# A change to a kernel

A Trainium2 kernel in Tile for eight cores. Each change is traced through the code before it is run; then its result is given, and at the end why.

## The inputs

From the reference program:

~~~python
kernel_name = 'mk_perceiver_d1_seqx_r4_85c551'
~~~

The reference program's inputs, by name, type and shape, before any split over the cores:

~~~text
x: bfloat16 [64, 32, 256]
ctx_1024: bfloat16 [64, 257, 256]
L0_xattn_Wq: bfloat16 [256, 256]
L0_xattn_bq: bfloat16 [256]
L0_xattn_Wk: bfloat16 [256, 256]
L0_xattn_bk: bfloat16 [256]
L0_xattn_Wv: bfloat16 [256, 256]
L0_xattn_bv: bfloat16 [256]
L0_attn_Wq: bfloat16 [256, 256]
L0_attn_bq: bfloat16 [256]
L0_attn_Wk: bfloat16 [256, 256]
L0_attn_bk: bfloat16 [256]
L0_attn_Wv: bfloat16 [256, 256]
L0_attn_bv: bfloat16 [256]
L0_attn_Wo: bfloat16 [256, 256]
L0_attn_bo: bfloat16 [256]
L0_ffn_gate_W: bfloat16 [256, 8]
L0_ffn_W1: bfloat16 [8, 256, 512]
L0_ffn_b1: bfloat16 [8, 512]
L0_ffn_W2: bfloat16 [8, 512, 256]
L0_ffn_b2: bfloat16 [8, 256]
~~~

## The kernel

This version passes the check below.

~~~python
import numpy as np
import ml_dtypes
from concourse import mybir
BF = mybir.dt.bfloat16
F32 = mybir.dt.float32
ALU = mybir.AluOpType
ACT = mybir.ActivationFunctionType
AX = mybir.AxisListType
ET = mybir.EngineType
def input_shard_spec():
    s = (("core_a", "core_b", "hbm"), None, None)
    return {"x": s, "ctx_1024": s}
def _consts():
    ident = np.eye(128, dtype=np.float32)
    p = np.arange(128)
    causal = np.where(np.arange(32)[None, :] <= (p % 32)[:, None], 0.0, -1e30)
    cmask = np.tile(causal, (1, 4))
    bmask = (p[:, None] // 32 == np.arange(4)[None, :]).astype(np.float32)
    om = (p[:, None] // 32 == np.arange(64)[None, :] // 16).astype(np.float32)
    bf = np.concatenate([ident, cmask, bmask, om], axis=1).astype(ml_dtypes.bfloat16)
    par = ((p % 32) // 16)
    t = np.arange(32, dtype=np.float64)[None, :]
    i = (p % 8).astype(np.float64)[:, None]
    th = t * np.power(10000.0, -2.0 * i / 16.0)
    c = np.cos(th) + np.sin(th)
    even = (par == 0).astype(np.float64)[:, None]
    f32 = np.concatenate([c * 0.25, c * even, c * (1.0 - even), bmask], axis=1).astype(np.float32)
    return bf, f32
TWEAK = {}
class Sched:
    LAT = 0.17
    BIAS = 0.08
    TICK = 3.413
    T0 = 1.57
    def __init__(self, rings, tweak):
        self.tweak = tweak
        self.eng = {}
        self.rings = {k: [0.0] * n for k, n in rings.items()}
        self.keys = {}
        self.chains = []
        self.cols = {}
        self.serial = 0
    def pe_dur(self, st, d):
        k = int((st - self.T0) // self.TICK)
        if self.cols.get(k - 1, 0) < 3060:
            f = 0.833
        elif self.cols.get(k - 2, 0) < 3060:
            f = 0.417
        else:
            f = 0.513
        return d * f / 0.513
    def add(self, prio, gen, t0=0.0, parent=""):
        code = gen.gi_code
        loc = [gen.gi_frame.f_locals[k] for k in code.co_varnames[:code.co_argcount]]
        nm = parent + code.co_name + "".join(str(v) for v in loc if isinstance(v, (int, str)))
        self.serial += 1
        self.chains.append([prio, self.serial, gen, t0, gen.send(None), nm, 0])
    def place(self, req, now):
        ready = max([now] + list(req[3])) if len(req) > 3 and req[3] is not None else now
        if isinstance(req[1], tuple):
            opts = [(max(ready, self.eng.get(e, 0.0)), d, e) for e, d in req[1]]
            return min(opts, key=lambda o: o[0] + o[1])
        return max(ready, self.eng.get(req[1], 0.0)), req[2], req[1]
    def run(self):
        while self.chains:
            best = None
            for c in self.chains:
                prio, n, gen, now, req, nm, cnt = c
                kind = req[0]
                if kind in ("op", "alloc"):
                    prio = prio + self.tweak.get((nm, cnt), 0.0)
                if kind == "op":
                    st = self.place(req, now)[0] + self.BIAS * prio
                elif kind == "alloc":
                    names = req[1] if isinstance(req[1], tuple) else (req[1],)
                    free = [f for nm in names for f in self.rings[nm] if f is not None]
                    if not free:
                        continue
                    st = max(now, min(free)) - 1e-6 + self.BIAS * prio
                elif kind == "wait":
                    if req[1] not in self.keys:
                        continue
                    st = now - 1e-6
                else:
                    st = now - 1e-6
                if best is None or (st, prio, n) < best[0]:
                    best = ((st, prio, n), c)
            assert best is not None, "schedule deadlock"
            c = best[1]
            prio, n, gen, now, req, nm, cnt = c
            kind = req[0]
            val = None
            if kind in ("op", "alloc"):
                c[6] += 1
            if kind == "op":
                st, d, e = self.place(req, now)
                if e == "pe":
                    n = d * 1000 / 0.513
                    d = self.pe_dur(st, d)
                    a, b = (st - self.T0) / self.TICK, (st + d - self.T0) / self.TICK
                    for k in range(int(a // 1), int(b // 1) + 1):
                        self.cols[k] = self.cols.get(k, 0) + n * (min(b, k + 1) - max(a, k)) / (b - a)
                self.eng[e] = st + d
                t = st + d + self.LAT
                val = (t, e) if isinstance(req[1], tuple) else t
                if len(req) <= 4 or not req[4]:
                    c[3] = t
            elif kind == "alloc":
                names = req[1] if isinstance(req[1], tuple) else (req[1],)
                f, k, i = min((max(f, now), k, (f, i)) for k, nm in enumerate(names) for i, f in enumerate(self.rings[nm]) if f is not None)
                i = i[1]
                c[3] = f
                self.rings[names[k]][i] = None
                val = (names[k], i) if isinstance(req[1], tuple) else i
            elif kind == "free":
                self.rings[req[1]][req[2]] = req[3] if len(req) > 3 else now
            elif kind == "wait":
                c[3] = max(now, self.keys[req[1]])
            elif kind == "spawn":
                self.add(c[0] if req[2] is None else req[2], req[1], now, nm + ".")
            elif kind == "set":
                self.keys[req[1]] = req[2] if len(req) > 2 else now
            try:
                c[4] = gen.send(val)
            except StopIteration:
                self.chains.remove(c)
def kernel(tc, ins, outs):
    nc = tc.nc
    out = outs[0]
    cbf_np, cf32_np = _consts()
    cbf_d = nc.inline_tensor(cbf_np, name="cbf")
    cf32_d = nc.inline_tensor(cf32_np, name="cf32")
    pe, dve, act, pool, sp = nc.tensor, nc.vector, nc.scalar, nc.gpsimd, nc.sync
    x, ctx = ins["x"], ins["ctx_1024"]
    BANK = 2048
    NHS = 4
    S = Sched({"s2": 2, "b1": 4, "hs": NHS}, TWEAK)
    with tc.sbuf_pool(name="w", bufs=1) as wp, tc.psum_pool(name="ps", bufs=1) as ps, \
            tc.manual_schedule(engines={ET.PE, ET.DVE, ET.Activation, ET.Pool, ET.SP}):
        cnt = [0]
        def W(shape, dt, name):
            cnt[0] += 1
            nm = "%s_%d" % (name, cnt[0])
            return wp.tile(shape, dt, name=nm, tag=nm)
        def bank(i, dt=F32, n=1):
            shape = [128, 512] if dt == F32 else [128, 1024]
            if n > 1:
                shape = [128, n, 512]
            cnt[0] += 1
            nm = "ps%d_%d" % (i, cnt[0])
            return ps.tile(shape, dt, name=nm, tag=nm, offset=i * BANK)
        def b1(i, dt=F32):
            return bank(4 + i, dt)
        def s2(i):
            return bank(2 * i, F32, 2)
        wz = W([128, 512], BF, "wz")
        clast = W([128, 2, 256], BF, "clast")
        pm = [W([128, 128], BF, "pm%d" % g) for g in range(2)]
        b2 = W([128, 256], BF, "b2")
        cwp = [W([128, 128], BF, "cwp%d" % g) for g in range(2)]
        eps = W([128, 1], F32, "eps")
        warm = W([128, 1], F32, "warm")
        dve.memset(eps[:], 1e-5)
        dve.memset(wz[:], 0.0)
        dve.memset(clast[:], 0.0)
        dve.memset(b2[:], 0.0)
        for g in range(2):
            dve.memset(pm[g][:], 0.0)
        for g in range(2):
            dve.memset(cwp[g][:], 0.0)
        act.preload_act_table_set("natural_log_exp_and_others")
        S.eng["dve"] = 1.5
        S.eng["act"] = 1.9
        S.eng["pe"] = 0.6
        qs_, t_sw, dmas = {"sp": [], "act": []}, [0.505], []
        def dma(o, i, key, mb, eng=None):
            if eng is pool:
                pool.dma_start(out=o, in_=i)
                t_sw[0] += 0.505
                S.eng["pool"] = t_sw[0]
                dmas.append((t_sw[0] + 0.7, len(dmas), mb, key))
            else:
                (eng or sp).dma_start(out=o, in_=i)
                qs_["act" if eng is act else "sp"].append((0.38, 0.0, 0.63, mb, key))
        def dma_t(o, i, key, mb):
            sp.dma_start_transpose(out=o, in_=i)
            qs_["sp"].append((0.54, 0.65, 0.65, mb, key))
        def wload(key, eng=None):
            t = W([128, 2, 256], BF, key)
            dma(t[:], ins[key].rearrange("(c p) f -> p c f", p=128), key, 0.131, eng)
            return t
        def load_bc(key):
            t = W([128, 256], BF, key)
            dma(t[:], ins[key][:].partition_broadcast(128), key, 0.065, pool)
            return t
        rows = W([40, 128], BF, "rows")
        dve.memset(rows[0:2, :], 0.0)
        gw = W([128, 2, 8], BF, "gw")
        cn = [W([128, 4, 2, 256], BF, "cn%d" % g) for g in range(2)]
        def load_ctx(g, h, eng=None):
            b0 = 4 * g + 2 * h
            dma(cn[g][:, 2 * h:2 * h + 2].rearrange("p b c d -> p b (c d)"), ctx[b0:b0 + 2, 0:256, :].rearrange("b (p c) d -> p b (c d)", c=2), "ctx%d%d" % (g, h), 0.262, eng)
        def load_row(o, key, n):
            dma(rows[o:o + n, :], ins[key].rearrange("(c p) -> c p", p=128), "r" + key, 0.0, pool)
        xs = W([128, 2, 256], BF, "xs")
        cbf = W([128, 324], BF, "cbfs")
        cf = W([128, 100], F32, "cfs")
        ident, cmask, bmask, onesbd = cbf[:, 0:128], cbf[:, 128:256], cbf[:, 256:260], cbf[:, 260:324]
        maskh = cf[:, 96:100]
        cflat = ctx.rearrange("b k d -> (b k) d")
        ctxT = [W([128, 2, 1040], BF, "ctxT%d" % g) for g in range(2)]
        wvxT = W([128, 2, 256], BF, "wvxT")
        wvT = W([128, 2, 256], BF, "wvT")
        woT = W([128, 2, 256], BF, "woT")
        def ctx_tr(g, c):
            r0 = 0 if g == 0 else 1016
            dma_t(ctxT[g][:, c, :], cflat[r0:r0 + 1040, c * 128:(c + 1) * 128], "ctxT%d%d" % (g, c), 0.3)
        rowq = W([2, 128], BF, "rowq")
        dma(rowq[:], ins["L0_xattn_bq"].rearrange("(c p) -> c p", p=128), "rowq", 0.0, pool)
        load_row(2, "L0_attn_bv", 2)
        load_row(36, "L0_attn_bq", 2)
        load_row(38, "L0_attn_bk", 2)
        dma(rows[4:36, :], ins["L0_ffn_b1"].rearrange("e (c p) -> (e c) p", p=128), "rows", 0.01, pool)
        dma(xs[:], x.rearrange("(g b) t d -> (b t) g d", g=2), "x", 0.12)
        wqx = wload("L0_xattn_Wq")
        wkx = wload("L0_xattn_Wk")
        dma(cbf[:], cbf_d[:, :], "cbf", 0.083, act)
        ctx_tr(0, 0)
        ctx_tr(0, 1)
        load_ctx(0, 0)
        load_ctx(0, 1)
        dma(clast[0:4, :, :], ctx[:, 256, :].rearrange("(g b) d -> b g d", g=2), "clast", 0.01)
        wvx = wload("L0_xattn_Wv")
        bvx = load_bc("L0_xattn_bv")
        ctx_tr(1, 0)
        ctx_tr(1, 1)
        wk = wload("L0_attn_Wk")
        wq = wload("L0_attn_Wq")
        dma(cf[:], cf32_d[:, :], "cf", 0.09)
        wv = wload("L0_attn_Wv")
        wo = wload("L0_attn_Wo")
        bos = load_bc("L0_attn_bo")
        load_ctx(1, 0)
        load_ctx(1, 1)
        dma(gw[:], ins["L0_ffn_gate_W"].rearrange("(c p) e -> p c e", p=128), "gw", 0.037)
        dma(b2[0:8, :], ins["L0_ffn_b2"][:, :], "b2", 0.0, pool)
        w1 = [W([128, 2, 512], BF, "w1_%d" % e) for e in range(8)]
        w2 = [W([128, 4, 256], BF, "w2_%d" % e) for e in range(8)]
        for e in range(8):
            dma(w1[e][:], ins["L0_ffn_W1"][e].rearrange("(c p) f -> p c f", p=128), "w1_%d" % e, 0.262)
            dma(w2[e][:], ins["L0_ffn_W2"][e].rearrange("(c p) f -> p c f", p=128), "w2_%d" % e, 0.262)
        tq, th = {"sp": 0.07, "act": 1.4}, 0.0
        while qs_["sp"] or qs_["act"]:
            q = min((q for q in qs_ if qs_[q]), key=lambda q: max(tq[q], th))
            iss, blk, lat, mb, key = qs_[q].pop(0)
            th = max(tq[q], th) + iss
            tq[q] = th + blk
            dmas.append((th + lat, len(dmas), mb, key))
        t_data = 0.0
        for st, _, mb, key in sorted(dmas):
            t_data = max(t_data, st) + mb / 0.33
            S.keys[key] = t_data + 0.92
        def op(e, d, deps=None, stay=False):
            return ("op", e, d, deps, stay)
        def evac(n, deps=None, stay=False, f=0.00052):
            return ("op", (("act", 0.05 + n * 0.00083), ("dve", 0.065 + n * f)), 0, deps, stay)
        def copy(e, o, i):
            if e == "act":
                act.copy(o, i)
            else:
                dve.tensor_copy(o, i)
        cols = W([128, 40], F32, "cols")
        colsb = W([128, 4], BF, "colsb")
        crow = W([128, 2], F32, "crow")
        bvb = W([128, 2, 128], BF, "bvb")
        amat = W([128, 2, 256], BF, "amat")
        def warmup():
            m = yield ("alloc", "b1")
            p = b1(m)
            for i in range(6):
                yield op("pe", 0.263, None, True)
                pe.matmul(p[:, :], lhsT=wz[:, 0:128], rhs=wz[:], start=True, stop=True, skip_group_check=True)
            yield ("free", "b1", m)
        def filler():
            while "x2T0" not in S.keys:
                m = yield ("alloc", "b1")
                p = b1(m)
                yield op("pe", 0.13)
                pe.matmul(p[:, 0:256], lhsT=wz[:, 0:128], rhs=wz[:, 0:256], start=True, stop=True, skip_group_check=True)
                yield ("free", "b1", m)
        def prep_a():
            yield ("wait", "L0_xattn_Wq")
            yield ("wait", "L0_xattn_Wk")
            m = yield ("alloc", "b1")
            p = b1(m)
            yield op("pe", 0.55)
            for i in range(2):
                for k in range(2):
                    pe.matmul(p[:, i * 256:(i + 1) * 256], lhsT=wqx[:, k, i * 128:(i + 1) * 128], rhs=wkx[:, k, :], start=(k == 0), stop=(k == 1))
            _, e = yield evac(512, f=0.00104)
            if e == "act":
                act.activation(amat[:].rearrange("p c d -> p (c d)"), p[:, :], ACT.Copy, scale=1.0 / 16)
            else:
                dve.tensor_scalar(amat[:].rearrange("p c d -> p (c d)"), p[:, :], 1.0 / 16, 0.0, ALU.mult, ALU.add)
            yield ("free", "b1", m)
            yield ("set", "amat")
        def prep_crow():
            yield ("wait", "rowq")
            yield ("wait", "cbf")
            m = yield ("alloc", "b1")
            p = b1(m, BF)
            yield op("pe", 0.1)
            pe.transpose(p[:, 0:2], rowq[:, :], ident[0:2, 0:2])
            yield op("dve", 0.07)
            dve.tensor_copy(colsb[:, 0:2], p[:, 0:2])
            yield ("free", "b1", m)
            yield ("wait", "L0_xattn_Wk")
            m = yield ("alloc", "b1")
            p = b1(m)
            yield op("pe", 0.15)
            for c in range(2):
                for k in range(2):
                    pe.matmul(p[:, c:c + 1], lhsT=wkx[:, k, c * 128:(c + 1) * 128], rhs=colsb[:, k:k + 1], start=(k == 0), stop=(k == 1))
            yield op("dve", 0.07)
            dve.tensor_scalar(crow[:], p[:, 0:2], 1.0 / 16, 0.0, ALU.mult, ALU.add)
            yield ("free", "b1", m)
            yield ("set", "crow")
        def prep_rows():
            for k in ("rows", "rL0_attn_bv", "rL0_attn_bq", "rL0_attn_bk", "cbf"):
                yield ("wait", k)
            m = yield ("alloc", "b1")
            p = b1(m, BF)
            yield op("pe", 0.1)
            pe.transpose(p[:, 0:40], rows[:, :], ident[0:40, 0:40])
            yield op("dve", 0.1)
            dve.tensor_copy(cols[:], p[:, 0:40])
            yield ("free", "b1", m)
            yield ("set", "cols")
            yield op("pool", 0.4)
            pool.tensor_copy(bvb[:], cols[:, 2:4].unsqueeze(2).to_broadcast([128, 2, 128]))
            yield ("set", "bvb")
        ctab = W([128, 2, 128], F32, "ctab")
        def prep_ctab():
            yield ("wait", "cf")
            for a in range(2):
                yield op("pool", 0.35)
                pool.tensor_copy(ctab[:, a, :].rearrange("p (b t) -> p b t", b=4), cf[:, 32 + 32 * a:64 + 32 * a].unsqueeze(1).to_broadcast([128, 4, 32]))
            yield ("set", "ctab")
        def prep_wt(w, key, t):
            yield ("wait", key)
            yield ("wait", "cbf")
            m = yield ("alloc", "b1")
            p = b1(m, BF)
            yield op("pe", 0.3)
            for ec in range(2):
                for fc in range(2):
                    pe.transpose(p[:, ec * 256 + fc * 128: ec * 256 + fc * 128 + 128], w[:, fc, ec * 128:(ec + 1) * 128], ident)
            _, e = yield evac(512)
            copy(e, t[:].rearrange("p c d -> p (c d)"), p[:, 0:512])
            yield ("free", "b1", m)
            yield ("set", key + "T")
        bo2 = W([128, 256], F32, "bo2")
        def prep_bo():
            yield ("wait", "L0_attn_WoT")
            yield ("wait", "bvb")
            m = yield ("alloc", "b1")
            p = b1(m)
            yield op("pe", 0.3)
            for k in range(2):
                pe.matmul(p[:, 0:256], lhsT=bvb[:, k, :], rhs=woT[:, k, :], start=(k == 0), stop=(k == 1))
            yield ("wait", "L0_attn_bo")
            yield op("dve", 0.33)
            dve.tensor_tensor(bo2[:], p[:, 0:256], bos[:], ALU.add)
            yield ("free", "b1", m)
            yield ("set", "bo2")
        def layernorm(src, dst, nm, dn=0.26):
            st = W([128, 6], F32, "st" + nm)
            mv = W([128, 2], F32, "mv" + nm)
            lv = W([128, 1], F32, "lv" + nm)
            rs = W([128, 1], F32, "rs" + nm)
            yield op("dve", 0.335)
            dve.bn_stats(st[:], src)
            yield op("dve", 0.075)
            dve.bn_aggr(mv[:], st[:])
            yield op("act", 0.15)
            act.activation(lv[:], mv[:, 1:2], ACT.Ln, bias=eps[:], scale=1.0)
            yield op("act", 0.07)
            act.activation(rs[:], lv[:], ACT.Exp, scale=-0.5)
            yield op("dve", dn)
            dve.tensor_scalar(dst, src, mv[:, 0:1], rs[:], ALU.subtract, ALU.mult)
        def xpose(src, dst):
            m = yield ("alloc", "b1")
            p = b1(m, BF)
            yield op("pe", 0.15)
            for c in range(2):
                pe.transpose(p[:, c * 128:(c + 1) * 128], src[:, c * 128:(c + 1) * 128], ident)
            _, e = yield evac(256)
            copy(e, dst[:].rearrange("p c d -> p (c d)"), p[:, 0:256])
            yield ("free", "b1", m)
        wqT = W([128, 2, 256], BF, "wqT")
        wkT = W([128, 2, 256], BF, "wkT")
        qT = [W([128, 2, 128], BF, "qT%d" % g) for g in range(2)]
        x1 = [W([128, 256], F32, "x1%d" % g) for g in range(2)]
        x2T = [W([128, 2, 128], BF, "x2T%d" % g) for g in range(2)]
        cw = [W([128, 8], F32, "cw%d" % g) for g in range(2)]
        acc = [W([128, 256], F32, "acc%d" % g) for g in range(2)]
        base2 = [W([128, 256], F32, "base2%d" % g) for g in range(2)]
        base = [W([128, 256], F32, "base%d" % g) for g in range(2)]
        xb = [W([128, 256], F32, "xb%d" % g) for g in range(2)]
        def x_chain(g):
            yield ("wait", "x")
            xn = W([128, 256], BF, "xn")
            xnT = W([128, 2, 128], BF, "xnT")
            yield from layernorm(xs[:, g, :], xn[:], "0%d" % g)
            yield ("wait", "cbf")
            yield from xpose(xn, xnT)
            yield ("wait", "amat")
            m = yield ("alloc", "b1")
            p = b1(m)
            yield op("pe", 0.3)
            for i in range(2):
                for k in range(2):
                    pe.matmul(p[:, i * 128:(i + 1) * 128], lhsT=amat[:, k, i * 128:(i + 1) * 128], rhs=xnT[:, k, :], start=(k == 0), stop=(k == 1))
            yield ("wait", "crow")
            yield op("dve", 0.335)
            dve.tensor_tensor(qT[g][:], p[:, 0:256].rearrange("p (c t) -> p c t", c=2), crow[:].unsqueeze(2).to_broadcast([128, 2, 128]), ALU.add)
            yield ("free", "b1", m)
            yield ("set", "qT%d" % g)
        def xb_chain(g):
            yield ("wait", "L0_xattn_bv")
            yield ("wait", "x")
            yield op("pool", 0.65)
            pool.tensor_tensor(xb[g][:], xs[:, g, :], bvx[:], ALU.add)
            yield ("set", "xb%d" % g)
        vbds = [W([128, 16, 64], BF, "vbd%d" % g) for g in range(2)]
        def vzero():
            for g in range(2):
                yield op("pool", 1.1, None, True)
                pool.memset(vbds[g][:], 0.0)
                yield ("set", "vz%d" % g)
        def main(g):
            vbd = vbds[g]
            yield ("wait", "qT%d" % g)
            yield ("wait", "ctxT%d0" % g)
            yield ("wait", "ctxT%d1" % g)
            k0 = 12 * g
            m = yield ("alloc", "b1")
            sx = b1(m)
            yield op("pe", 0.3)
            for dc in range(2):
                for b in range(4):
                    pe.matmul(sx[32 * b:32 * b + 32, 0:257], lhsT=qT[g][:, dc, 32 * b:32 * b + 32], rhs=ctxT[g][:, dc, k0 + b * 257:k0 + (b + 1) * 257], start=(dc == 0), stop=(dc == 1), tile_position=(0, 32 * b), skip_group_check=True)
            nmx = W([128, 1], F32, "nmx")
            ssum = W([128, 1], F32, "ssum")
            rin = W([128, 1], F32, "rin")
            pexp = W([128, 258], BF, "pexp")
            yield op("dve", 0.335)
            dve.tensor_reduce(nmx[:], sx[:, 0:257], AX.X, ALU.max, negate=True)
            te = yield op("act", 0.45)
            act.activation(pexp[:, 0:257], sx[:, 0:257], ACT.Exp, bias=nmx[:], scale=1.0, accum_out=ssum[:])
            yield ("free", "b1", m)
            def pm_chain():
                yield op("dve", 0.08, [te])
                dve.tensor_tensor(pm[g][:, 0:4], bmask, pexp[:, 256:257].to_broadcast([128, 4]), ALU.mult)
                yield ("set", "pm%d" % g)
                yield op("dve", 0.075)
                dve.reciprocal(rin[:], ssum[:])
                yield ("set", "rin%d" % g)
            yield ("spawn", pm_chain(), None)
            m = yield ("alloc", "b1")
            tp = b1(m, BF)
            yield op("pe", 0.12, None, True)
            for c in range(2):
                pe.transpose(tp[:, c * 128:(c + 1) * 128], pexp[:, 0:256].rearrange("p (k c) -> p k c", c=2)[:, :, c], ident)
            yield ("wait", "pm%d" % g)
            yield op("pe", 0.07)
            pe.transpose(tp[:, 256:384], pm[g][:], ident)
            pT = W([128, 3, 128], BF, "pT")
            _, e = yield evac(384)
            copy(e, pT[:].rearrange("p c d -> p (c d)"), tp[:, 0:384])
            yield ("free", "b1", m)
            yield ("wait", "ctx%d0" % g)
            yield ("wait", "ctx%d1" % g)
            yield ("wait", "clast")
            m = yield ("alloc", "b1")
            zp = b1(m)
            for b in range(4):
                tz = yield op("pe", 0.14, None, True)
                if b == 0:
                    for dc in range(2):
                        pe.matmul(zp[:, dc * 128:(dc + 1) * 128], lhsT=clast[:, g, dc * 128:(dc + 1) * 128], rhs=pT[:, 2, :], start=(dc == 0), stop=False, skip_group_check=True)
                for dc in range(2):
                    for c in range(2):
                        pe.matmul(zp[:, dc * 128 + 32 * b: dc * 128 + 32 * b + 32], lhsT=cn[g][:, b, c, dc * 128:(dc + 1) * 128], rhs=pT[:, c, 32 * b:32 * b + 32], start=False, stop=(c == 1), skip_group_check=True)
            zT = W([128, 2, 128], BF, "zT")
            _, e = yield evac(256, [tz], f=0.00104)
            copy(e, zT[:].rearrange("p c d -> p (c d)"), zp[:, 0:256])
            yield ("free", "b1", m)
            yield ("wait", "L0_xattn_WvT")
            m = yield ("alloc", "b1")
            o = b1(m)
            yield op("pe", 0.26)
            for k in range(2):
                pe.matmul(o[:, 0:256], lhsT=zT[:, k, :], rhs=wvxT[:, k, :], start=(k == 0), stop=(k == 1))
            yield ("wait", "xb%d" % g)
            yield ("wait", "rin%d" % g)
            yield op("dve", 0.4)
            dve.scalar_tensor_tensor(x1[g][:], o[:, 0:256], rin[:], xb[g][:], ALU.mult, ALU.add)
            yield ("free", "b1", m)
            xn = W([128, 256], BF, "xn1")
            xT = W([128, 2, 128], BF, "x1T")
            x1b = W([128, 256], F32, "x1b")
            x1h = W([128, 256], BF, "x1h")
            x1l = W([128, 256], BF, "x1l")
            def resid():
                yield ("wait", "bo2")
                yield op("pool", 0.65)
                pool.tensor_tensor(x1b[:], x1[g][:], bo2[:], ALU.add)
                yield op("pool", 0.35)
                pool.tensor_copy(x1h[:], x1b[:])
                yield op("pool", 0.65)
                pool.tensor_tensor(x1l[:], x1b[:], x1h[:], ALU.subtract)
                yield ("set", "x1l%d" % g)
            yield ("spawn", resid(), None)
            yield from layernorm(x1[g][:], xn[:], "1%d" % g, 0.325)
            yield from xpose(xn, xT)
            yield ("wait", "L0_attn_WkT")
            yield ("wait", "L0_attn_WqT")
            yield ("wait", "cols")
            yield ("wait", "ctab")
            mk = yield ("alloc", "b1")
            kp = b1(mk)
            mq = yield ("alloc", "b1")
            qp = b1(mq)
            tkq = [[0, 0], [0, 0]]
            for j, wT in ((0, wkT), (1, wqT)):
                for i in range(2):
                    tkq[j][i] = yield op("pe", 0.13, None, True)
                    for k in range(2):
                        pe.matmul((kp, qp)[j][:, i * 128:(i + 1) * 128], lhsT=wT[:, k, i * 128:(i + 1) * 128], rhs=xT[:, k, :], start=(k == 0), stop=(k == 1))
            km = W([128, 2, 2, 128], BF, "km")
            qs = W([128, 2, 128], BF, "qs")
            qb = W([128, 2, 128], F32, "qb")
            def qchain():
                for dc in range(2):
                    tb = yield op("act", 0.25, [tkq[1][1]], True)
                    act.activation(qb[:, dc, :], qp[:, dc * 128:(dc + 1) * 128], ACT.Identity, bias=cols[:, 36 + dc:37 + dc], scale=1.0)
                    t = yield op("pool", 0.41, [tb], True)
                    pool.tensor_tensor(qs[:, dc, :].rearrange("p (b t) -> p b t", b=4), qb[:, dc, :].rearrange("p (b t) -> p b t", b=4),
                                       cf[:, 0:32].unsqueeze(1).to_broadcast([128, 4, 32]), ALU.mult)
                    yield ("set", "qs%d%d" % (g, dc), t)
                yield ("free", "b1", mq, tb)
            if g:
                yield ("spawn", qchain(), None)
            ma = yield ("alloc", "s2")
            sa = s2(ma)
            mb = yield ("alloc", "s2")
            sb = s2(mb)
            sh = [sa, sb]
            yield op("pe", 0.27, None, True)
            for h in range(2):
                for r in range(2):
                    pe.matmul(sh[h][:, r, 0:128], lhsT=ident, rhs=cmask, start=True, stop=False, skip_group_check=True)
            tkm = [0, 0]
            for dc in range(2):
                tkm[dc] = yield op("dve", 0.4, [tkq[0][1]], True)
                dve.scalar_tensor_tensor(km[:, :, dc, :], kp[:, dc * 128:(dc + 1) * 128].unsqueeze(1).to_broadcast([128, 2, 128]),
                                         cols[:, 38 + dc:39 + dc], ctab[:], ALU.add, ALU.mult)
                if g == 0:
                    t = yield op("dve", 0.265, [tkq[1][1]], True)
                    dve.scalar_tensor_tensor(qs[:, dc, :].rearrange("p (b t) -> p b t", b=4),
                                             qp[:, dc * 128:(dc + 1) * 128].rearrange("p (b t) -> p b t", b=4),
                                             cols[:, 36 + dc:37 + dc], cf[:, 0:32].unsqueeze(1).to_broadcast([128, 4, 32]), ALU.add, ALU.mult)
                    yield ("set", "qs%d%d" % (g, dc), t)
            if g == 0:
                yield ("free", "b1", mq, t)
            yield ("free", "b1", mk, tkm[1])
            def vchain():
                yield ("wait", "L0_attn_WvT")
                def vhalf(hv):
                    mv_ = yield ("alloc", "b1")
                    v4 = b1(mv_)
                    yield op("pe", 0.25)
                    for b in range(4):
                        for k in range(2):
                            for h4 in (2 * hv, 2 * hv + 1):
                                pe.matmul(v4[32 * h4:32 * h4 + 32, b * 64:(b + 1) * 64].rearrange("p (a d) -> p a d", d=16), lhsT=xT[:, k, 32 * b:32 * b + 32],
                                          rhs=wvT[:, k, :].rearrange("p (a h d) -> p a h d", a=4, h=4)[:, :, h4, :],
                                          start=(b == 0 and k == 0), stop=(k == 1), tile_position=(0, 32 * h4), skip_group_check=True)
                    yield ("wait", "vz%d" % g)
                    _, e = yield ("op", (("act", 0.53), ("dve", 0.66)), 0)
                    for h4 in (2 * hv, 2 * hv + 1):
                        q4 = slice(32 * h4, 32 * h4 + 32)
                        if e == "act":
                            act.copy(vbd[q4, :, h4 * 16:(h4 + 1) * 16], v4[q4, 0:256].rearrange("p (x d) -> p x d", d=16))
                        else:
                            dve.tensor_copy(vbd[q4, :, h4 * 16:(h4 + 1) * 16], v4[q4, 0:256].rearrange("p (x d) -> p x d", d=16))
                    yield ("free", "b1", mv_)
                    yield ("set", "vbd%d_%d" % (g, hv))
                yield ("spawn", vhalf(0), None)
                yield from vhalf(1)
                yield ("wait", "vbd%d_0" % g)
                yield ("set", "vbd%d" % g)
            yield ("spawn", vchain(), 2 + 3 * g)
            def smm(h, dc):
                for r in range(2):
                    r4 = 2 * h + r
                    for b in range(4):
                        pe.matmul(sh[h][32 * b:32 * b + 32, r, dc * 64:(dc + 1) * 64].rearrange("p (a k) -> p a k", a=2), lhsT=qs[32 * r4:32 * r4 + 32, dc, 32 * b:32 * b + 32],
                                  rhs=km[32 * r4:32 * r4 + 32, :, dc, 32 * b:32 * b + 32], start=False, stop=True, tile_position=(32 * r4, 32 * b), skip_group_check=True)
            nm = W([128, 16], BF, "nm")
            ex = W([128, 2, 4, 64], BF, "ex")
            PT = W([128, 2, 2, 128], BF, "PT")
            def half_chain(h, t0):
                yield op("dve", 0.34, [t0])
                dve.tensor_reduce(nm[:, h * 8:(h + 1) * 8].rearrange("p (r h) -> p r h", r=2), sh[h][:, :, 0:128].rearrange("p r (h k) -> p r h k", k=32), AX.X, ALU.max, negate=True)
                yield op("pe", 0.14)
                for r in range(2):
                    pe.matmul(sh[h][:, r, 0:128].rearrange("p (h k) -> p h k", k=32), lhsT=ident, rhs=nm[:, h * 8 + r * 4:h * 8 + (r + 1) * 4].unsqueeze(2).to_broadcast([128, 4, 32]), start=False, stop=True, skip_group_check=True)
                yield op("act", 0.28)
                act.activation(ex[:, :, 2 * h:2 * h + 2, :].rearrange("p c r x -> p r c x"), sh[h][:, :, 0:128].rearrange("p r (c x) -> p r c x", c=2), ACT.Exp)
                yield ("free", "s2", (ma, mb)[h])
                m = yield ("alloc", "b1")
                tp = b1(m, BF)
                yield op("pe", 0.14)
                for dc in range(2):
                    pe.transpose(tp[:, dc * 128:(dc + 1) * 128], ex[:, dc, 2 * h:2 * h + 2, :].rearrange("p r x -> p (r x)"), ident)
                _, e = yield evac(256)
                copy(e, PT[:, h].rearrange("p c d -> p (c d)"), tp[:, 0:256])
                yield ("free", "b1", m)
                yield ("set", "PT%d%d" % (g, h))
            ts = [0, 0]
            for dc in range(2):
                yield ("wait", "qs%d%d" % (g, dc))
                for h in range(2):
                    ts[h] = yield op("pe", 0.15, [tkm[dc]], True)
                    smm(h, dc)
                    if dc == 1:
                        yield ("spawn", half_chain(h, ts[h]), None)
            for h in range(2):
                yield ("wait", "PT%d%d" % (g, h))
            my = yield ("alloc", "s2")
            y = bank(2 * my)
            su = bank(2 * my + 1)
            tsu = 0
            for h in range(2):
                tsu = yield op("pe", 0.16, None, True)
                for dc in range(2):
                    pe.matmul(su[64 * h:64 * h + 64, dc * 128:(dc + 1) * 128], lhsT=onesbd, rhs=PT[:, h, dc, :], start=(dc == 0), stop=True, tile_position=(0, 64 * h), skip_group_check=True)
            yield ("wait", "vbd%d" % g)
            ty = 0
            for h in range(2):
                ty = yield op("pe", 0.28, None, True)
                for dc in range(2):
                    for b in range(4):
                        pe.matmul(y[64 * h:64 * h + 64, dc * 128 + b * 32:dc * 128 + b * 32 + 32], lhsT=vbd[:, b * 4 + dc * 2 + h, :], rhs=PT[:, h, dc, b * 32:(b + 1) * 32],
                                  start=(dc == 0 and b == 0), stop=True, tile_position=(0, 64 * h), skip_group_check=True)
            yT = W([128, 2, 128], BF, "yT")
            yield ("wait", "x1l%d" % g)
            mo = yield ("alloc", "b1")
            obank = (b1(mo), mo)
            yield op("pe", 0.27, None, True)
            pe.matmul(obank[0][:, 0:256], lhsT=ident, rhs=x1h[:], start=True, stop=False, skip_group_check=True)
            pe.matmul(obank[0][:, 0:256], lhsT=ident, rhs=x1l[:], start=False, stop=False, skip_group_check=True)
            ls = W([128, 256], F32, "ls")
            rc = W([128, 256], F32, "rc")
            yield op("act", 0.28, [tsu])
            act.activation(ls[:], su[:, 0:256], ACT.Ln)
            yield op("act", 0.28)
            act.activation(rc[:], ls[:], ACT.Exp, scale=-1.0)
            yield op("dve", 0.335, [ty])
            dve.tensor_tensor(yT[:].rearrange("p c t -> p (c t)"), y[:, 0:256], rc[:], ALU.mult)
            yield ("free", "s2", my)
            o, mo = obank
            yield op("pe", 0.26)
            for k in range(2):
                pe.matmul(o[:, 0:256], lhsT=yT[:, k, :], rhs=woT[:, k, :], start=False, stop=(k == 1), skip_group_check=True)
            x2 = W([128, 256], F32, "x2")
            x2n = W([128, 256], BF, "x2n")
            yield from layernorm(o[:, 0:256], x2n[:], "2%d" % g, 0.45)
            def basec():
                tc2 = yield op("act", 0.27)
                act.copy(x2[:], o[:, 0:256])
                yield ("free", "b1", mo, tc2)
                yield op("pool", 0.65)
                pool.tensor_tensor(base[g][:], x2[:], x2n[:], ALU.add)
                yield ("set", "base%d" % g)
            yield ("spawn", basec(), 8)
            yield from xpose(x2n, x2T[g])
            yield ("set", "x2T%d" % g)
            yield ("wait", "gw")
            m = yield ("alloc", "b1")
            lp = b1(m)
            yield op("pe", 0.1)
            for k in range(2):
                pe.matmul(lp[:, 0:8], lhsT=x2T[g][:, k, :], rhs=gw[:, k, :], start=(k == 0), stop=(k == 1))
            m8 = W([128, 8], F32, "m8")
            dl = W([128, 8], F32, "dl")
            exg = W([128, 8], F32, "exg")
            tot = W([128, 1], F32, "tot")
            em = W([128, 8], F32, "em")
            s2_ = W([128, 1], F32, "s2")
            den = W([128, 1], F32, "den")
            rd = W([128, 1], F32, "rd")
            yield op("dve", 0.08)
            dve.max(m8[:], lp[:, 0:8])
            yield op("dve", 0.13)
            dve.tensor_scalar(dl[:], lp[:, 0:8], m8[:, 0:1], 0.0, ALU.subtract, ALU.add)
            yield op("act", 0.2)
            act.activation(exg[:], dl[:], ACT.Exp, accum_out=tot[:])
            yield op("dve", 0.14)
            dve.scalar_tensor_tensor(em[:], lp[:, 0:8], m8[:, 1:2], exg[:], ALU.is_ge, ALU.mult, accum_out=s2_[:])
            yield ("free", "b1", m)
            yield op("dve", 0.07)
            dve.scalar_tensor_tensor(den[:], tot[:], 1e-8, s2_[:], ALU.mult, ALU.add)
            yield op("dve", 0.075)
            dve.reciprocal(rd[:], den[:])
            yield op("dve", 0.13)
            dve.tensor_scalar(cw[g][:], em[:], rd[:], 0.0, ALU.mult, ALU.add)
            yield ("set", "cw%d" % g)
            yield op("pool", 0.15)
            pool.tensor_copy(cwp[g][:, 0:8], cw[g][:])
            yield ("wait", "b2")
            m = yield ("alloc", "b1")
            tp = b1(m, BF)
            yield op("pe", 0.08)
            pe.transpose(tp[:, 0:128], cwp[g][:], ident)
            cwT = W([128, 128], BF, "cwT")
            _, e = yield evac(128)
            copy(e, cwT[:], tp[:, 0:128])
            yield ("free", "b1", m)
            m = yield ("alloc", "b1")
            bp = b1(m)
            yield op("pe", 0.13)
            pe.matmul(bp[:, 0:256], lhsT=cwT[:], rhs=b2[:], start=True, stop=True)
            yield ("wait", "base%d" % g)
            yield op("dve", 0.335)
            dve.tensor_tensor(base2[g][:], bp[:, 0:256], base[g][:], ALU.add)
            yield ("free", "b1", m)
            yield ("set", "accb%d" % g)
        outb = [W([128, 256], BF, "outb%d" % g) for g in range(2)]
        hsb = [W([128, 4, 128], BF, "hs%d" % i) for i in range(NHS)]
        def expert(g, e):
            yield ("wait", "x2T%d" % g)
            if (g, e) != (0, 0):
                pg, pe_ = (g, e - 1) if e else (g - 1, 7)
                yield ("wait", "w1done%d_%d" % (pg, pe_))
            yield ("wait", "w1_%d" % e)
            hi = yield ("alloc", "hs")
            hs = hsb[hi]
            ring, m = yield ("alloc", ("s2", "b1"))
            left = [2]
            def relu(half, hp, tw, slot):
                t, en = yield ("op", (("act", 0.5), ("dve", 0.52)), 0, [tw])
                for ci in range(2):
                    c = half * 2 + ci
                    bc = cols[:, 4 + e * 4 + c:5 + e * 4 + c]
                    if en == "act":
                        act.activation(hs[:, c, :], hp[:, ci * 128:(ci + 1) * 128], ACT.Relu, bias=bc, scale=1.0)
                    else:
                        dve.tensor_scalar(hs[:, c, :], hp[:, ci * 128:(ci + 1) * 128], bc, 0.0, ALU.add, ALU.max)
                left[0] -= 1
                if ring == "b1":
                    yield ("free", "b1", slot)
                elif left[0] == 0:
                    yield ("free", "s2", slot)
                yield ("set", "hs%d_%d_%d" % (g, e, half))
            for half in range(2):
                if ring == "s2":
                    hp = bank(2 * m + half)
                else:
                    if half == 1:
                        m = yield ("alloc", "b1")
                    hp = b1(m)
                tw = yield op("pe", 0.27)
                for ci in range(2):
                    c = half * 2 + ci
                    for k in range(2):
                        pe.matmul(hp[:, ci * 128:(ci + 1) * 128], lhsT=w1[e][:, k, c * 128:(c + 1) * 128], rhs=x2T[g][:, k, :], start=(k == 0), stop=(k == 1))
                if half == 1:
                    yield ("set", "w1done%d_%d" % (g, e), tw - S.LAT)
                yield ("spawn", relu(half, hp, tw, m), None)
            yield ("wait", "w2_%d" % e)
            if (g, e) == (1, 7):
                yield ("wait", "cw1")
                yield ("wait", "accd1_6")
                for th in range(2):
                    tr = slice(64 * th, 64 * th + 64)
                    m = yield ("alloc", "b1")
                    o = b1(m)
                    for half in range(2):
                        yield ("wait", "hs1_7_%d" % half)
                        tw = yield op("pe", 0.26, None, True)
                        for c in (2 * half, 2 * half + 1):
                            pe.matmul(o[tr, 0:256], lhsT=hs[:, c, tr], rhs=w2[e][:, c, :], start=(c == 0), stop=(c == 3), tile_position=(0, 64 * th), skip_group_check=True)
                    yield op("dve", 0.4, [tw], True)
                    dve.scalar_tensor_tensor(outb[g][tr, :], o[tr, 0:256], cw[g][tr, e:e + 1], acc[g][tr, :], ALU.mult, ALU.add)
                yield ("set", "accd1_7", S.eng["dve"])
                return
            oring, m = yield ("alloc", ("b1", "s2"))
            o = b1(m) if oring == "b1" else bank(2 * m)
            for half in range(2):
                yield ("wait", "hs%d_%d_%d" % (g, e, half))
                yield op("pe", 0.26, None, half == 0)
                for c in (2 * half, 2 * half + 1):
                    pe.matmul(o[:, 0:256], lhsT=hs[:, c, :], rhs=w2[e][:, c, :], start=(c == 0), stop=(c == 3))
            yield ("free", "hs", hi)
            yield ("wait", "cw%d" % g)
            if e == 0:
                yield ("wait", "accb%d" % g)
            if e:
                yield ("wait", "accd%d_%d" % (g, e - 1))
            yield op("dve", 0.4)
            dve.scalar_tensor_tensor((acc if e < 7 else outb)[g][:], o[:, 0:256], cw[g][:, e:e + 1], (acc if e else base2)[g][:], ALU.mult, ALU.add)
            yield ("free", oring, m)
            yield ("set", "accd%d_%d" % (g, e))
        S.add(0, warmup())
        S.add(7, filler(), 5.0)
        S.add(1, prep_a())
        S.add(1, prep_crow())
        S.add(3, prep_rows())
        S.add(1, x_chain(0))
        S.add(0, main(0))
        S.add(4, xb_chain(0))
        S.add(4, x_chain(1))
        S.add(5, xb_chain(1))
        S.add(3, prep_wt(wk, "L0_attn_Wk", wkT))
        S.add(3, prep_wt(wq, "L0_attn_Wq", wqT))
        S.add(3, prep_wt(wvx, "L0_xattn_Wv", wvxT))
        S.add(4, prep_wt(wv, "L0_attn_Wv", wvT))
        S.add(4, prep_wt(wo, "L0_attn_Wo", woT))
        S.add(4, prep_bo())
        S.add(6, prep_ctab())
        S.add(3, vzero(), 7.5)
        S.add(5, main(1))
        for g in range(2):
            for e in range(8):
                S.add(6 + 2 * g, expert(g, e))
        every = [W([128, 8, 256], BF, "every%d" % g) for g in range(2)]
        od = out.rearrange("(r g b) t d -> g (b t) r d", g=2, b=4)
        S.run()
        parts = [(0, slice(0, 128)), (1, slice(0, 64)), (1, slice(64, 128))]
        with tc.collective(replica_groups=[list(range(8))], shared_outs=[every[0][:], every[1][:]], sems=3) as cc:
            for (g, pr), sem in zip(parts, cc.sems):
                cc.remote_dma_broadcast_einops(every[g][pr], outb[g][pr], remote_sem=sem, repeat="R p f -> S p R f")
            for (g, pr), sem in zip(parts, cc.sems):
                cc.wait_inc(sem, 16, acquire=[every[g][pr]])
                sp.dma_start(out=od[g][pr], in_=every[g][pr])
~~~

## The check

Each version is built for the chip and then run in the instruction-level simulator with its race detector on. The run must end, and the outputs must be finite and agree with the reference within bounds. A version can fail by a data race, a semaphore race, a deadlock, NaN or inf, wrong values, a read of memory that it has not written, or a refusal by the build. The simulator fills memory that was never written with NaN and refuses most reads of bytes that still belong to an earlier tile. Tile gives a tile its slot at its first write; tiles of one tag take their slots in the order in which the code first writes them, while other ready work may be reordered; a deadlock over slots is found when the kernel is built.

## Change 1, to the kernel above

~~~diff
--- before.py
+++ after.py
@@ -11,20 +11,18 @@
     s = (("core_a", "core_b", "hbm"), None, None)
     return {"x": s, "ctx_1024": s}
 def _consts():
-    ident = np.eye(128, dtype=np.float32)
     p = np.arange(128)
     causal = np.where(np.arange(32)[None, :] <= (p % 32)[:, None], 0.0, -1e30)
     cmask = np.tile(causal, (1, 4))
     bmask = (p[:, None] // 32 == np.arange(4)[None, :]).astype(np.float32)
-    om = (p[:, None] // 32 == np.arange(64)[None, :] // 16).astype(np.float32)
-    bf = np.concatenate([ident, cmask, bmask, om], axis=1).astype(ml_dtypes.bfloat16)
+    bf = np.concatenate([cmask, bmask], axis=1).astype(ml_dtypes.bfloat16)
     par = ((p % 32) // 16)
     t = np.arange(32, dtype=np.float64)[None, :]
     i = (p % 8).astype(np.float64)[:, None]
     th = t * np.power(10000.0, -2.0 * i / 16.0)
     c = np.cos(th) + np.sin(th)
     even = (par == 0).astype(np.float64)[:, None]
-    f32 = np.concatenate([c * 0.25, c * even, c * (1.0 - even), bmask], axis=1).astype(np.float32)
+    f32 = np.concatenate([c * 0.25, c * even, c * (1.0 - even), bmask, np.eye(128)], axis=1).astype(np.float32)
     return bf, f32
 TWEAK = {}
 class Sched:
@@ -203,10 +201,14 @@
         def load_row(o, key, n):
             dma(rows[o:o + n, :], ins[key].rearrange("(c p) -> c p", p=128), "r" + key, 0.0, pool)
         xs = W([128, 2, 256], BF, "xs")
-        cbf = W([128, 324], BF, "cbfs")
-        cf = W([128, 100], F32, "cfs")
-        ident, cmask, bmask, onesbd = cbf[:, 0:128], cbf[:, 128:256], cbf[:, 256:260], cbf[:, 260:324]
-        maskh = cf[:, 96:100]
+        cbf = W([128, 132], BF, "cbfs")
+        cf = W([128, 228], F32, "cfs")
+        identt = W([128, 128], BF, "ident")
+        dve.memset(identt[:], 1.0)
+        pool.affine_select(out=identt[:], in_=identt[:], pattern=[[1, 128]], compare_op=ALU.is_equal, fill=0.0, base=0, channel_multiplier=-1)
+        t_sw[0] += 0.35
+        ident, cmask, bmask = identt[:], cbf[:, 0:128], cbf[:, 128:132]
+        ident32 = cf[:, 100:228]
         cflat = ctx.rearrange("b k d -> (b k) d")
         ctxT = [W([128, 2, 1040], BF, "ctxT%d" % g) for g in range(2)]
         wvxT = W([128, 2, 256], BF, "wvxT")
@@ -221,10 +223,12 @@
         load_row(36, "L0_attn_bq", 2)
         load_row(38, "L0_attn_bk", 2)
         dma(rows[4:36, :], ins["L0_ffn_b1"].rearrange("e (c p) -> (e c) p", p=128), "rows", 0.01, pool)
-        dma(xs[:], x.rearrange("(g b) t d -> (b t) g d", g=2), "x", 0.12)
+        xg = x.rearrange("(g b) t d -> g (b t) d", g=2)
+        dma(xs[:, 0, :], xg[0], "x0", 0.065)
+        dma(xs[:, 1, :], xg[1], "x1", 0.065, act)
         wqx = wload("L0_xattn_Wq")
         wkx = wload("L0_xattn_Wk")
-        dma(cbf[:], cbf_d[:, :], "cbf", 0.083, act)
+        dma(cbf[:], cbf_d[:, :], "cbf", 0.034, act)
         ctx_tr(0, 0)
         ctx_tr(0, 1)
         load_ctx(0, 0)
@@ -236,7 +240,7 @@
         ctx_tr(1, 1)
         wk = wload("L0_attn_Wk")
         wq = wload("L0_attn_Wq")
-        dma(cf[:], cf32_d[:, :], "cf", 0.09)
+        dma(cf[:], cf32_d[:, :], "cf", 0.15)
         wv = wload("L0_attn_Wv")
         wo = wload("L0_attn_Wo")
         bos = load_bc("L0_attn_bo")
@@ -291,22 +295,26 @@
         def prep_a():
             yield ("wait", "L0_xattn_Wq")
             yield ("wait", "L0_xattn_Wk")
-            m = yield ("alloc", "b1")
-            p = b1(m)
-            yield op("pe", 0.55)
-            for i in range(2):
+            def ahalf(i):
+                m = yield ("alloc", "b1")
+                p = b1(m)
+                yield op("pe", 0.27)
                 for k in range(2):
-                    pe.matmul(p[:, i * 256:(i + 1) * 256], lhsT=wqx[:, k, i * 128:(i + 1) * 128], rhs=wkx[:, k, :], start=(k == 0), stop=(k == 1))
-            _, e = yield evac(512, f=0.00104)
-            if e == "act":
-                act.activation(amat[:].rearrange("p c d -> p (c d)"), p[:, :], ACT.Copy, scale=1.0 / 16)
-            else:
-                dve.tensor_scalar(amat[:].rearrange("p c d -> p (c d)"), p[:, :], 1.0 / 16, 0.0, ALU.mult, ALU.add)
-            yield ("free", "b1", m)
+                    pe.matmul(p[:, 0:256], lhsT=wqx[:, k, i * 128:(i + 1) * 128], rhs=wkx[:, k, :], start=(k == 0), stop=(k == 1))
+                _, e = yield evac(256, f=0.00104)
+                if e == "act":
+                    act.activation(amat[:, i, :], p[:, 0:256], ACT.Copy, scale=1.0 / 16)
+                else:
+                    dve.tensor_scalar(amat[:, i, :], p[:, 0:256], 1.0 / 16, 0.0, ALU.mult, ALU.add)
+                yield ("free", "b1", m)
+                yield ("set", "amat%d" % i)
+            yield ("spawn", ahalf(0), None)
+            yield ("spawn", ahalf(1), None)
+            yield ("wait", "amat0")
+            yield ("wait", "amat1")
             yield ("set", "amat")
         def prep_crow():
             yield ("wait", "rowq")
-            yield ("wait", "cbf")
             m = yield ("alloc", "b1")
             p = b1(m, BF)
             yield op("pe", 0.1)
@@ -326,7 +334,7 @@
             yield ("free", "b1", m)
             yield ("set", "crow")
         def prep_rows():
-            for k in ("rows", "rL0_attn_bv", "rL0_attn_bq", "rL0_attn_bk", "cbf"):
+            for k in ("rows", "rL0_attn_bv", "rL0_attn_bq", "rL0_attn_bk"):
                 yield ("wait", k)
             m = yield ("alloc", "b1")
             p = b1(m, BF)
@@ -348,7 +356,6 @@
             yield ("set", "ctab")
         def prep_wt(w, key, t):
             yield ("wait", key)
-            yield ("wait", "cbf")
             m = yield ("alloc", "b1")
             p = b1(m, BF)
             yield op("pe", 0.3)
@@ -408,11 +415,10 @@
         base = [W([128, 256], F32, "base%d" % g) for g in range(2)]
         xb = [W([128, 256], F32, "xb%d" % g) for g in range(2)]
         def x_chain(g):
-            yield ("wait", "x")
+            yield ("wait", "x%d" % g)
             xn = W([128, 256], BF, "xn")
             xnT = W([128, 2, 128], BF, "xnT")
             yield from layernorm(xs[:, g, :], xn[:], "0%d" % g)
-            yield ("wait", "cbf")
             yield from xpose(xn, xnT)
             yield ("wait", "amat")
             m = yield ("alloc", "b1")
@@ -428,7 +434,7 @@
             yield ("set", "qT%d" % g)
         def xb_chain(g):
             yield ("wait", "L0_xattn_bv")
-            yield ("wait", "x")
+            yield ("wait", "x%d" % g)
             yield op("pool", 0.65)
             pool.tensor_tensor(xb[g][:], xs[:, g, :], bvx[:], ALU.add)
             yield ("set", "xb%d" % g)
@@ -441,6 +447,7 @@
         def main(g):
             vbd = vbds[g]
             yield ("wait", "qT%d" % g)
+            yield ("wait", "cbf")
             yield ("wait", "ctxT%d0" % g)
             yield ("wait", "ctxT%d1" % g)
             k0 = 12 * g
@@ -610,6 +617,9 @@
                                   rhs=km[32 * r4:32 * r4 + 32, :, dc, 32 * b:32 * b + 32], start=False, stop=True, tile_position=(32 * r4, 32 * b), skip_group_check=True)
             nm = W([128, 16], BF, "nm")
             ex = W([128, 2, 4, 64], BF, "ex")
+            sme = W([128, 2, 2, 4], F32, "sme")
+            rsm = W([128, 2, 2, 4], F32, "rsm")
+            RED = ("dve", 0.4)
             PT = W([128, 2, 2, 128], BF, "PT")
             def half_chain(h, t0):
                 yield op("dve", 0.34, [t0])
@@ -620,6 +630,13 @@
                 yield op("act", 0.28)
                 act.activation(ex[:, :, 2 * h:2 * h + 2, :].rearrange("p c r x -> p r c x"), sh[h][:, :, 0:128].rearrange("p r (c x) -> p r c x", c=2), ACT.Exp)
                 yield ("free", "s2", (ma, mb)[h])
+                def sumc():
+                    yield op(RED[0], RED[1])
+                    {"pool": pool, "dve": dve}[RED[0]].tensor_reduce(sme[:, h], ex[:, :, 2 * h:2 * h + 2, :].rearrange("p c r (a k) -> p c (r a) k", k=32), AX.X, ALU.add)
+                    yield op("dve", 0.08)
+                    dve.reciprocal(rsm[:, h], sme[:, h])
+                    yield ("set", "rsm%d%d" % (g, h))
+                yield ("spawn", sumc(), None)
                 m = yield ("alloc", "b1")
                 tp = b1(m, BF)
                 yield op("pe", 0.14)
@@ -642,11 +659,6 @@
             my = yield ("alloc", "s2")
             y = bank(2 * my)
             su = bank(2 * my + 1)
-            tsu = 0
-            for h in range(2):
-                tsu = yield op("pe", 0.16, None, True)
-                for dc in range(2):
-                    pe.matmul(su[64 * h:64 * h + 64, dc * 128:(dc + 1) * 128], lhsT=onesbd, rhs=PT[:, h, dc, :], start=(dc == 0), stop=True, tile_position=(0, 64 * h), skip_group_check=True)
             yield ("wait", "vbd%d" % g)
             ty = 0
             for h in range(2):
@@ -662,12 +674,15 @@
             yield op("pe", 0.27, None, True)
             pe.matmul(obank[0][:, 0:256], lhsT=ident, rhs=x1h[:], start=True, stop=False, skip_group_check=True)
             pe.matmul(obank[0][:, 0:256], lhsT=ident, rhs=x1l[:], start=False, stop=False, skip_group_check=True)
-            ls = W([128, 256], F32, "ls")
+            tsu = 0
+            for h in range(2):
+                yield ("wait", "rsm%d%d" % (g, h))
+                tsu = yield op("pe", 0.28, None, True)
+                for dc in range(2):
+                    pe.matmul(su[64 * h:64 * h + 64, dc * 128:(dc + 1) * 128], lhsT=rsm[:, h, dc, :].unsqueeze(2).to_broadcast([128, 4, 16]), rhs=ident32, start=(dc == 0), stop=True, tile_position=(0, 64 * h), skip_group_check=True)
             rc = W([128, 256], F32, "rc")
-            yield op("act", 0.28, [tsu])
-            act.activation(ls[:], su[:, 0:256], ACT.Ln)
-            yield op("act", 0.28)
-            act.activation(rc[:], ls[:], ACT.Exp, scale=-1.0)
+            yield op("act", 0.27, [tsu], True)
+            act.copy(rc[:], su[:, 0:256])
             yield op("dve", 0.335, [ty])
             dve.tensor_tensor(yT[:].rearrange("p c t -> p (c t)"), y[:, 0:256], rc[:], ALU.mult)
             yield ("free", "s2", my)
~~~

### Trace

1. The diff, in its order.
 - `_consts`: the bf16 table loses the identity and `om` (324 to 132 columns). The fp32 table gains `np.eye(128)` (100 to 228).
 - Tiles: `cbf` and `cf` change width, and `identt` [128,128] bf16 is built by a DVE memset and a Pool `affine_select`. `ident`, `cmask`, `bmask` move, `ident32` is new, `onesbd` and `maskh` go.
 - Loads: `x` is split into `x0` (SP) and `x1` (ACT). Some cost figures for `cbf` and `cf` change.
 - `prep_a`: two spawned halves, each with its own b1 bank, write `amat[:, i, :]`.
 - `cbf` waits leave `prep_crow`, `prep_rows`, `prep_wt` and `x_chain`. One is added in `main`. Waits on `x` become `x%d`.
 - `main`: new `sme`, `rsm`, `RED` and the chain `sumc`. The ones-matmuls into `su` go. New fp32 matmuls into `su` come after the `obank` matmuls. Ln and Exp are replaced by one `act.copy`.

2. Constant widths. The bf16 part is `cmask` 128 + `bmask` 4 = 132, matching `W([128, 132], BF, "cbfs")`, with slices 0:128 and 128:132. The fp32 part is 32+32+32+4+128 = 228, so columns 100:228 are exactly the eye. The readers `cf[:, 0:32]` and `cf[:, 32 + 32 * a:64 + 32 * a]` keep their columns. Neither removed name has a remaining reader: `onesbd` fed only the deleted matmul, and nothing printed used `maskh`.

3. Does `affine_select` give an identity? The tile is 1.0 everywhere. The index is 0 + 1·j − 1·p; where it equals 0 the input stays, elsewhere fill 0.0. Row 0 keeps column 0, row 64 column 64, row 127 column 127. It runs on Pool over SBUF bf16 in place, no PSUM. The memset is traced before it on DVE and every transpose is traced later, inside `S.run()`, so Tile orders all three from their accesses. The Trainium skill does not say which compare ops the instruction takes; `ALU.is_equal` is an ordinary compare, and no printed rule stands against it.

4. Removed `cbf` waits. Those keys only steer the trace-time scheduler `S`; hardware semaphores come from Tile's tracking. What is still read from `cbf`? `cmask` in the mask matmuls and `bmask` in `pm_chain`, both after `yield ("wait", "cbf")` in `main`; the DMA itself is traced before `S.run()` in any case. `ident` no longer lives there. Nothing is read ahead of its write.

5. Split load. `xg` is g, (b t), d: xg[0] is [128,256] into `xs[:, 0, :]`, xg[1] into `xs[:, 1, :]`. Together they cover the former tile. Could some chain still wait for key `x`, never set? `x_chain` and `xb_chain` are the only waiters and both were renamed. Keys `x0` and `x1` come from the DMA list and clash with none of `x2T0`, `x1l0`, `xb0`.

6. `prep_a` halves. Half 0: p[:, 0:256], k = 0 start, k = 1 stop, one whole group in its own bank, evacuated to `amat[:, 0, :]`. Half 1 does the same into `amat[:, 1, :]`. The previous layout was p[:, i*256:...] flattened to (c d), so the contents match. Each half holds one b1 slot and waits for nothing while holding it; `amat` is set after both. No cycle over the four slots arises. `ahalf(i)` has an integer argument, which `Sched.add` reads as for other generators; `half_chain`'s `h` now is captured by `sumc`, as `expert`'s `e` already is by `relu`.

7. `sumc`. `ex` is [128, 2, 4, 64]; the slice `2 * h:2 * h + 2` gives p, c=2, r=2, x=64, split a=2, k=32. Strides are c 256, r 64, a 32, so (r a) merges to 4 steps of 32. Reducing X over k gives [128,2,4], the shape of `sme[:, h]`. The output is fp32, so no low-precision sum. `ex` for this h was just written by the ACT Exp, a tracked read-after-write across engines; the reciprocal after the reduce is the same-engine case where the Vector page warns of stale small statistics without a semaphore, and Tile emits that wait from the RAW dependency. Over h = 0 and 1 all of `rsm` is written. Each causal row includes its own position and its maximum gives about 1, so sums stay positive.

8. Does the new `su` equal the reciprocal of the old one? Old: row m of half h summed PT partitions in block m//16; PT's partition is r·64 + a·32 + k, so block = 2r + a. New: lhsT is `rsm[:, h, dc, :]` broadcast to [128,4,16], so column m carries (r a) = m//16, and with the identity out[m, n] = rsm[n, h, dc, m//16]. For m = 0 block 0, m = 40 block 2, m = 63 block 3. Columns n are query partitions in both. Multiplication by 1/sum replaces exp(−ln sum); agreement is as good or better.

9. Is that matmul legal? Both operands are fp32 SBUF tiles, K = 128, M = 64, N = 128, output partitions 64h..64h+63 with tile (0, 64h): column position agrees with the output start. Output is 512 bytes at column 0 or 512 in one 2 KiB bank. The PSUM page names a forced col_grp for float32r and fp8 DoubleRow, not for plain fp32. The stationary operand's step 0 sits in a free dimension, dim 0 steps one row. All 128 rows of both operands are written, so no 0·NaN appears.

10. Written-bits. dc = 0 with start clears bank bits on quadrants 64h/32 and the next, then writes columns 0:128. dc = 1 without start finds clear bits on columns 128:256 and overwrites. If fp32 runs as several passes, later passes add onto set bits. h = 1 touches the other two quadrants, so it cannot clear h = 0.

11. Moved `su` writes: could another tile take bank 2·my+1 in the gap? The s2 slot stays held until `("free", "s2", my)`, after `yT`. The chain holds my and mo while waiting for `rsm`; `sumc` needs only DVE ops and no slot, so the trace always advances. Emission order is a valid serial order, so engine queues cannot cross-wait.

12. `rc`: `act.copy(rc[:], su[:, 0:256])` follows the four matmuls and precedes the `yT` multiply in the trace, which reads one PSUM operand (`y`) and one SBUF operand. The scheduler's omitted dependency on `rc` alters estimated times, and through them perhaps the emission order, but not the data: Tile tracks `rc`. ACT reads bank 2·my+1 and DVE reads bank 2·my, so no collision.

13. Space falls: `ls` (1 KiB, twice) goes, while `identt`, `cf`, `sme` and `rsm` add about 1 KiB against `cbf`'s loss.

14. Weighing: no fault followed through. The riskiest access is the fp32 broadcast matmul into `su`; its index identity in step 8 and `start=(dc == 0)` close it. The residual doubt is builder acceptance of that operand and of `affine_select`. A pass is forecast.

Verdict before the run: it passes the check (chance of passing: 84 in 100).

### Result

The version was refused by the build.

~~~text
AssertionError: matmul: the stationary operand (lhsT) lowers to [[16, 128], [1, 4], [0, 16]], which must be a [K, M] pattern with exactly one free dimension (got 3 dims including the partition dim); slice or rearrange lhsT so its free dims merge (the compiler back end: "RHS AP can only have one free dimension")
~~~

## Trying a fix

The message reads the stationary operand as partitions `[16, 128]` (one `rsm` row is 2·2·4 = 16 elements), `[1, 4]` for the four sums, and `[0, 16]` for the repeat. Steps 1 and 0 cannot merge, so M = 64 stands as two free dimensions where one is required. The line is the new `su` matmul with `lhsT=rsm[:, h, dc, :].unsqueeze(2).to_broadcast([128, 4, 16])`. Step 9 of the trace checked only that step 0 lies outside dim 0. The repair here stores each reciprocal 16 times, so that the 64 columns run with step 1. Swapping operands would put queries on the output partitions, so a copy in `sumc`, before `rsm%d%d` is set, fits best. The other broadcast operand, `nm`, is a moving one; the remaining stationary operands have one free dimension.

~~~diff
--- before.py
+++ after.py
@@ -620,4 +620,5 @@
             sme = W([128, 2, 2, 4], F32, "sme")
             rsm = W([128, 2, 2, 4], F32, "rsm")
+            rsx = W([128, 2, 8, 16], F32, "rsx")
             RED = ("dve", 0.4)
             PT = W([128, 2, 2, 128], BF, "PT")
@@ -636,4 +637,6 @@
                     yield op("dve", 0.08)
                     dve.reciprocal(rsm[:, h], sme[:, h])
+                    yield op("dve", 0.2)
+                    dve.tensor_copy(rsx[:, h], rsm[:, h].rearrange("p c x -> p (c x)").unsqueeze(2).to_broadcast([128, 8, 16]))
                     yield ("set", "rsm%d%d" % (g, h))
                 yield ("spawn", sumc(), None)
@@ -680,5 +683,5 @@
                 tsu = yield op("pe", 0.28, None, True)
                 for dc in range(2):
-                    pe.matmul(su[64 * h:64 * h + 64, dc * 128:(dc + 1) * 128], lhsT=rsm[:, h, dc, :].unsqueeze(2).to_broadcast([128, 4, 16]), rhs=ident32, start=(dc == 0), stop=True, tile_position=(0, 64 * h), skip_group_check=True)
+                    pe.matmul(su[64 * h:64 * h + 64, dc * 128:(dc + 1) * 128], lhsT=rsx[:, h, 4 * dc:4 * dc + 4, :].rearrange("p x d -> p (x d)"), rhs=ident32, start=(dc == 0), stop=True, tile_position=(0, 64 * h), skip_group_check=True)
             rc = W([128, 256], F32, "rc")
             yield op("act", 0.27, [tsu], True)
~~~

Blocks 4·dc to 4·dc + 3 of `rsx` hold 16 copies each, so lhsT becomes 64 adjacent columns and column m still carries block m//16. The copy precedes the key, and Tile tracks it against the reciprocal and the matmul. `rsx` costs 1 KiB per group, 2 KiB in all, about what the removed `ls` freed. No slot is added. The remaining risk is a fault hidden behind this assertion, such as the fp32 matmul at a 64-column tile; it seems small. Chance of passing: 84 in 100.

The patched version passed the check.

The run confirms that the 64-column view of `rsx` is accepted and that the fp32 sums pass; the patched version was not run on a chip. The patch cures the fault for the check. It adds one DVE copy per half and takes 1 KiB per group; the reciprocal could perhaps write the repeats itself, untried. "checked only that step 0 lies outside dim 0" is too narrow: step 9 also checked K, M, N, the output and dim 0's step.

## Why change 1 failed

The rule comes from the message: after lowering, the free dims of the stationary operand must merge into one. Two dims with counts above 1 merge only when the outer step equals the inner step times the inner count. Before the change these lines were protected because `lhsT=onesbd` was a plain column slice, while the broadcast of several dims in the same chain was a moving operand.

On a chip. The build refuses this version, so no program exists and nothing reaches a chip.

The trace in hindsight. Step 9 went wrong. Its sentence "The stationary operand's step 0 sits in a free dimension, dim 0 steps one row." tests the partition rule for operands and assumes that any free pattern behind it may serve as weights. The strides were never written out, although step 8 had already counted 4 blocks of 16 repeats, which one step cannot walk. The kernel also showed the safe form: `bvb` stores its broadcast in a tile before it stands in `lhsT`. Step 14 named the right operand as the riskiest and left its acceptance by the builder as a residual doubt, yet closed it with its index arithmetic and with `start=(dc == 0)`, neither of which bears on its form. Step 9 also writes "column 0 or 512"; 512 there is a byte offset, the column is 128. The patched version keeps the index identity of step 8, and it passed.

To carry over. When a change puts a broadcast or rearranged view into `lhsT`, write out its lowered `[step, count]` pairs and check that the free dims merge into one; the same view being accepted as `rhs` proves nothing for the stationary side.
